# A change to a kernel

A Trainium2 kernel in raw Bass for eight cores. Each change is traced through the code before it is run; then its result is given, and at the end why.

## The inputs

From the reference program:

~~~python
kernel_name = 'mk_seq_preln_d1_jaxref_1024_676e24'
def setup_inputs(seed: int = 0):
    np.random.seed(seed)
    _w = jnp.asarray
    def _L0_attn_setup():
        import jax, jax.numpy as jnp
        import numpy as np
        key = jax.random.key(seed)
        k1, k2, k3 = jax.random.split(key, 3)
        B, S, D, N = (2, 2048, 1024, 16)
        H = D // N
        x = jax.random.normal(k1, (B, S, D), dtype=jnp.float32)
        W_qkv = jax.random.normal(k2, (N, D, 3 * H), dtype=jnp.float32) / np.sqrt(D).astype(np.float32)
        W_out = jax.random.normal(k3, (N, H, D), dtype=jnp.float32) / np.sqrt(D).astype(np.float32)
        return {'x': x, 'W_qkv': W_qkv, 'W_out': W_out}
    _L0_attn_in = _L0_attn_setup()
    def _L0_ffn_setup():
        import jax, jax.numpy as jnp
        import numpy as np
        B, S, D = (4, 2048, 1024)
        N_EXPERTS, EXPERT_SIZE = (16, 256)
        WIDTH = N_EXPERTS * EXPERT_SIZE
        key = jax.random.key(seed)
        k_x, k_w1, k_w2, k_g = jax.random.split(key, 4)
        x = jax.random.normal(k_x, (B, S, D), dtype=jnp.float32)
        w1 = jax.random.normal(k_w1, (D, WIDTH), dtype=jnp.float32) / np.sqrt(D).astype(np.float32)
        b1 = jnp.zeros((WIDTH,), dtype=jnp.float32)
        w2 = jax.random.normal(k_w2, (WIDTH, D), dtype=jnp.float32) / np.sqrt(WIDTH).astype(np.float32)
        b2 = jnp.zeros((D,), dtype=jnp.float32)
        return {'x': x, 'w1': w1, 'b1': b1, 'w2': w2, 'b2': b2}
    _L0_ffn_in = _L0_ffn_setup()
    _d = {
        "L0_attn_x": _L0_attn_in["x"],
        "L0_attn_W_qkv": _L0_attn_in["W_qkv"],
        "L0_attn_W_out": _L0_attn_in["W_out"],
        "L0_ffn_w1": _L0_ffn_in["w1"],
        "L0_ffn_b1": _L0_ffn_in["b1"],
        "L0_ffn_w2": _L0_ffn_in["w2"],
        "L0_ffn_b2": _L0_ffn_in["b2"],
    }
    _x0 = _d["L0_attn_x"]
    _d["L0_attn_x"] = jax.random.normal(jax.random.fold_in(jax.random.key(seed), 1), (8, 2048, 1024), dtype=_x0.dtype)
    del _x0
    return _d
~~~

## The kernel

This version passes the check below.

~~~python
import numpy as np
from contextlib import ExitStack
import concourse.bass as bass
import concourse.mybir as mybir
from concourse.bass_utils import run_bass_kernel_spmd
F32 = mybir.dt.float32
BF16 = mybir.dt.bfloat16
AF = mybir.ActivationFunctionType
ALU = mybir.AluOpType
AP = bass.AP
S = 2048
D = 1024
NH = 16
HD = 64
NPAIR = NH // 2
TC = 16
DC = 8
W1N = 4096
NWW = 32
TF = 512
NG = S // TF
EPS = 1e-5
NEG = -1e10
STEPS = [(qb, j) for qb in range(4) for j in range(4 * qb + 4)]
NST = len(STEPS)
NSTEP = NPAIR * NST
NP = 5
WLAG, FLAG = 4, 7
ORDER = """
    pffff pf pfp ff
    pppp pffff fpfpp pf pfpp ppp pfpp pffpf
    pfff fpfpp pffff ff pfpp pfpfp pfp pfff pp p pf pfpfp
    pfpp pfff ffpfppp pfff pfff pfpf pfp pfp pfpp pp pfp pfpfpf - pfpp pp pppp
""".split()
ORDER = [o.replace("-", "") for o in ORDER]
assert len(ORDER) == NST
FIRST = [sum(o.count("f") for o in ORDER[:i]) for i in range(NST + 1)]
assert FIRST[NST] == 64
def pv_steps():
    out, half = [], 0
    for n in range(NSTEP):
        for _ in range(ORDER[n % NST].count("p") if n > 0 else 0):
            if half < 2 * (n + 1):
                half += 1
                if half % 2 == 0:
                    out.append(n)
    return out + [NSTEP] * (NSTEP - len(out))
PV_STEP = pv_steps()
LAST = [n for n in range(NSTEP) if STEPS[n % NST][1] == 4 * STEPS[n % NST][0] + 3]
def step_cols(n):
    pair, si = divmod(n, NST)
    qb, j = STEPS[si]
    qlo = max(128 * j, 512 * qb)
    return pair, qb, j, qlo, 512 * (qb + 1) - qlo, qlo - 512 * qb
def is_last(n):
    qb, j = STEPS[n % NST]
    return j == 4 * qb + 3
def build_program():
    nc = bass.Bass("TRN2", target_bir_lowering=False)
    x_d = nc.dram_tensor("x", [S, D], F32, kind="ExternalInput")
    wqk_d = nc.dram_tensor("wqk", [NPAIR, 128, DC * 256], F32, kind="ExternalInput")
    wv_d = nc.dram_tensor("wv", [2, 128, DC * 512], F32, kind="ExternalInput")
    wout_d = nc.dram_tensor("wout", [NH, HD, D], F32, kind="ExternalInput")
    w1_d = nc.dram_tensor("w1", [D, W1N], F32, kind="ExternalInput")
    b1_d = nc.dram_tensor("b1", [128, NWW], F32, kind="ExternalInput")
    w2_d = nc.dram_tensor("w2", [W1N, D], F32, kind="ExternalInput")
    b2_d = nc.dram_tensor("b2", [1, D], F32, kind="ExternalInput")
    identf_d = nc.dram_tensor("identf", [128, 128], F32, kind="ExternalInput")
    maskd_d = nc.dram_tensor("maskd", [128, 256], F32, kind="ExternalInput")
    y_d = nc.dram_tensor("y", [S, D], F32, kind="ExternalOutput")
    w1b_d = nc.dram_tensor("w1b", [8, 128, DC * 512], BF16, kind="Internal")
    w2b_d = nc.dram_tensor("w2b", [128, NWW * D], BF16, kind="Internal")
    with ExitStack() as ctx:
        def sb(name, shape, dt):
            return ctx.enter_context(nc.sbuf_tensor(name, shape, dt))
        def sem(name):
            return ctx.enter_context(nc.semaphore(name))
        x_sb = sb("x_sb", [128, TC, D], F32)
        lnf_sb = sb("lnf_sb", [128, DC, S], BF16)
        wstage = sb("wstage", [128, 8, 1024], BF16)
        identb = sb("identb_sb", [128, 128], BF16)
        maskd = sb("maskd_sb", [128, 256], BF16)
        b1c_sb = sb("b1c_sb", [128, NWW], F32)
        ones_sb = sb("ones_sb", [128, 128], BF16)
        with nc.sbuf_tensor("wqk0_sb", [128, DC * 256], BF16) as wqk0_sb:
            pass
        b2_sb = sb("b2_sb", [128, D], F32)
        WBp_sb = sb("WBp_sb", [128, NPAIR, HD], F32)
        with nc.sbuf_tensor("lntm_sb", [128, 4, D], BF16) as lntm_sb:
            pass
        osc_sb = sb("osc_sb", [128, 2, 1024], F32)
        bst_sb = sb("bst_sb", [128, 2, 12], F32)
        bag_sb = sb("bag_sb", [128, 16, 2], F32)
        rsd_sb = sb("rsd_sb", [128, 16, 2], F32)
        r16_sb = sb("r16_sb", [128, 16], F32)
        cst_sb = sb("cst_sb", [128, 2], F32)
        actx = ExitStack()
        def asb(name, shape, dt):
            return actx.enter_context(nc.sbuf_tensor(name, shape, dt))
        v_all = asb("v_all", [128, TC, NPAIR, 192], BF16)
        qpair = asb("qpair", [128, 2, S], BF16)
        with nc.sbuf_tensor("k0_sb", [128, S], BF16):
            with nc.sbuf_tensor("wout_sb", [128, DC, D], BF16) as wout_sb:
                pass
        kpair = asb("kpair", [128, 2, S], BF16)
        p_sb = asb("p_sb", [128, NP, 1024], BF16)
        rec_sb = asb("rec_sb", [128, 512], F32)
        t_sb = asb("t_sb", [128, TC, 128], BF16)
        actx.close()
        w2hi_sb = sb("w2hi_sb", [128, 16, D], BF16)
        h1_sb = sb("h1_sb", [128, NWW, TF], BF16)
        lnf2_sb = sb("lnf2_sb", [128, 2, DC, TF], BF16)
        with nc.psum_tensor([128, 8, 1024], BF16) as arenab:
            pass
        arena = ctx.enter_context(nc.psum_tensor([128, 8, 512], F32))
        AR = 8 * 512
        def bankap(b, n=512, row0=0, rows=128):
            return AP(arena, row0 * AR + b * 512, [[AR, rows], [1, n]])
        def w2ap(ww, col):
            if ww < 16:
                return AP(lnf_sb, ww * D + col, [[16 * D, 128], [1, 512]])
            return AP(w2hi_sb, (ww - 16) * D + col, [[16 * D, 128], [1, 512]])
        def slotap(s, dims):
            return AP(wstage, s * 1024, [[8 * 1024, 128]] + dims)
        x_in = [sem(f"x_in{c}") for c in range(TC)]
        cst_in, mask_in, b1_in = sem("cst_in"), sem("mask_in"), sem("b1_in")
        wout_in = [sem(f"wout_in{i}") for i in range(4)]
        wv_in = [sem(f"wv_in{i}") for i in range(2)]
        wqk0_in = sem("wqk0_in")
        wqk_in = [sem(f"wqk_in{i}") for i in range(4)]
        w1_cast, w2_cast = sem("w1_cast"), sem("w2_cast")
        w1b_in = [sem(f"w1b_in{i}") for i in range(2)]
        w2b_in = [sem(f"w2b_in{i}") for i in range(4)]
        b2_in, y_out = sem("b2_in"), sem("y_out")
        pe_wb, pe_tp, pe_v, pe_qk = sem("pe_wb"), sem("pe_tp"), sem("pe_v"), sem("pe_qk")
        pe_s, pe_fh, pe_f = sem("pe_s"), sem("pe_fh"), sem("pe_f")
        pe_pvh, pe_pv = sem("pe_pvh"), sem("pe_pv")
        pe_f1, pe_f2 = sem("pe_f1"), sem("pe_f2")
        act_qk = sem("act_qk")
        act_rstd, act_lnf, act_v = sem("act_rstd"), sem("act_lnf"), sem("act_v")
        act_p = sem("act_p")
        act_k, act_oc = sem("act_k"), sem("act_oc")
        dve_init, dve_wb, dve_st = sem("dve_init"), sem("dve_wb"), sem("dve_st")
        dve_ln, dve_q = sem("dve_ln"), sem("dve_q")
        dve_oc, dve_t = sem("dve_oc"), sem("dve_t")
        dve_h1, dve_y = sem("dve_h1"), sem("dve_y")
        pool_b2, pool_ones = sem("pool_b2"), sem("pool_ones")
        def sync(e):
            for c in range(TC):
                e.dma_start(
                    x_sb[:, c, :], AP(x_d, c * 128 * D, [[D, 128], [1, D]])
                ).then_inc(x_in[c], 16)
            e.dma_start(b1c_sb[:, :], b1_d.ap()).then_inc(b1_in, 16)
            def w1_load(n):
                e.dma_start(
                    slotap(4 * (n % 2), [[1, DC * 512]]),
                    AP(w1b_d, (n % 8) * 128 * DC * 512, [[DC * 512, 128], [1, DC * 512]]),
                ).then_inc(w1b_in[n % 2], 16)
            e.wait_ge(w1_cast, 16 * 8)
            for n in range(2):
                e.wait_ge(pe_f, 24 + 4 * n)
                w1_load(n)
            e.wait_ge(w2_cast, 16 * 8)
            for i in range(4):
                if i == 2:
                    e.wait_ge(pe_pv, NSTEP)
                buf = lnf_sb if i < 2 else w2hi_sb
                e.dma_start(
                    AP(buf, (i % 2) * 8 * D, [[16 * D, 128], [1, 8 * D]]),
                    AP(w2b_d, i * 8 * D, [[NWW * D, 128], [1, 8 * D]]),
                ).then_inc(w2b_in[i], 16)
            for g in range(NG):
                for n in range(8 * g + 2, min(8 * g + 10, 8 * NG)):
                    e.wait_ge(pe_f1, 4 * (n - 2) + 4)
                    w1_load(n)
                for i in range(8 * g, 8 * g + 8):
                    e.wait_ge(dve_y, i + 1)
                    e.dma_start(
                        AP(y_d, (i // 2) * 128 * D + 512 * (i % 2), [[D, 128], [1, 512]]),
                        x_sb[:, i // 2, 512 * (i % 2):512 * (i % 2) + 512],
                    ).then_inc(y_out, 16)
            e.wait_ge(b1_in, 16)
            for c in range(TC):
                e.wait_ge(x_in[c], 16)
            for i in range(4):
                e.wait_ge(w2b_in[i], 16)
            for i in range(2):
                e.wait_ge(w1b_in[i], 16 * 16)
            e.wait_ge(y_out, 16 * 8 * NG)
        def gpsimd(e):
            e.dma_start(identb[:, :], identf_d.ap()).then_inc(cst_in, 16)
            e.dma_start(
                wqk0_sb[:, :], AP(wqk_d, 0, [[DC * 256, 128], [1, DC * 256]])
            ).then_inc(wqk0_in, 16)
            for h in range(2):
                if h == 1:
                    e.wait_ge(x_in[11], 16)
                    e.dma_start(maskd[:, :], maskd_d.ap()).then_inc(mask_in, 16)
                e.dma_start(
                    slotap(4 * h, [[1, DC * 512]]),
                    AP(wv_d, h * 128 * DC * 512, [[DC * 512, 128], [1, DC * 512]]),
                ).then_inc(wv_in[h], 16)
            e.wait_ge(x_in[TC - 1], 16)
            for k in range(4):
                e.dma_start(
                    wout_sb[:, 2 * k:2 * k + 2, :],
                    AP(wout_d, k * 256 * D, [[D, 128], [128 * D, 2], [1, D]]),
                ).then_inc(wout_in[k], 16)
            e.wait_ge(dve_ln, TC)
            e.memset(
                AP(v_all, 64, [[TC * NPAIR * 192, 128], [192, TC * NPAIR], [1, 64]]), 1.0
            ).then_inc(pool_ones)
            for n in range(1, NPAIR):
                if n <= 4:
                    e.wait_ge(pe_v, TC if n <= 2 else 2 * TC)
                else:
                    e.wait_ge(pe_f, 4 * (n - 4))
                e.dma_start(
                    slotap(2 * ((n - 1) % 4), [[1, DC * 256]]),
                    AP(wqk_d, n * 128 * DC * 256, [[DC * 256, 128], [1, DC * 256]]),
                ).then_inc(wqk_in[(n - 1) % 4], 16)
                if n == 4:
                    e.dma_start(b2_sb[:, :], AP(b2_d, 0, [[0, 128], [1, D]])).then_inc(b2_in, 16)
                if n >= 4:
                    for k in range(2 * n - 8, 2 * n - 6):
                        e.dma_start(
                            AP(w1b_d, k * 128 * DC * 512, [[DC * 512, 128], [512, DC], [1, 512]]),
                            AP(w1_d, 512 * k, [[W1N, 128], [128 * W1N, DC], [1, 512]]),
                        ).then_inc(w1_cast, 16)
                        e.dma_start(
                            AP(w2b_d, 4 * k * D, [[NWW * D, 128], [D, 4], [1, D]]),
                            AP(w2_d, 4 * k * 128 * D, [[D, 128], [128 * D, 4], [1, D]]),
                        ).then_inc(w2_cast, 16)
            e.wait_ge(b2_in, 16)
            for c in range(TC):
                e.wait_ge(dve_ln, TC + 4 * (c // 4) + 4)
                e.tensor_add(x_sb[:, c, :], x_sb[:, c, :], b2_sb[:, :]).then_inc(pool_b2)
            e.wait_ge(cst_in, 16)
            e.wait_ge(mask_in, 16)
            e.wait_ge(w1_cast, 16 * 8)
            e.wait_ge(w2_cast, 16 * 8)
            for i in range(4):
                e.wait_ge(wout_in[i], 16)
            e.wait_ge(wqk0_in, 16)
            for i in range(2):
                e.wait_ge(wv_in[i], 16)
            for i in range(4):
                e.wait_ge(wqk_in[i], 32 if i < 3 else 16)
        def tensor(e):
            def transposes(buf, bank):
                for dc in range(DC):
                    mm = e.transpose(
                        AP(arenab, bank * 1024 + dc * 128, [[2 * AR, 128], [1, 128]]),
                        lntm_sb[:, buf, dc * 128:(dc + 1) * 128], identb[:, :])
                mm.then_inc(pe_tp)
            def ln1_transposes(c):
                e.wait_ge(dve_ln, c + 1)
                if c >= 2:
                    e.wait_ge(act_lnf, c - 1)
                transposes(c % 4, c % 2)
            def v_half(u):
                h, c = divmod(u, TC)
                if c == 0:
                    e.wait_ge(wv_in[h], 16)
                if h == 0:
                    e.wait_ge(act_lnf, c + 1)
                if u >= 4:
                    e.wait_ge(act_v, u - 3)
                for dc in range(DC):
                    mm = e.matmul(
                        bankap(2 + u % 4),
                        lnf_sb[:, dc, c * 128:(c + 1) * 128],
                        AP(wstage, 4 * h * 1024 + dc * 512, [[8 * 1024, 128], [1, 512]]),
                        start=(dc == 0), stop=(dc == DC - 1),
                        skip_group_check=True)
                mm.then_inc(pe_v)
            def qk_first(m):
                ch, dc = divmod(m, DC)
                g, isk = ch // 2, ch % 2
                if m == 0:
                    e.wait_ge(wqk0_in, 16)
                if dc == 0:
                    e.wait_ge(act_lnf, 4 * g + 4)
                if dc == 0 and ch >= 2:
                    e.wait_ge(act_qk, ch - 1)
                mm = e.matmul(
                    bankap(6 + isk),
                    wqk0_sb[:, dc * 256 + isk * 128:dc * 256 + isk * 128 + 128],
                    lnf_sb[:, dc, g * 512:(g + 1) * 512],
                    start=(dc == 0), stop=(dc == DC - 1), skip_group_check=True)
                if dc == DC - 1:
                    mm.then_inc(pe_qk)
            def qk(pair, m):
                g, u = divmod(m, 16)
                turn, dc = u // 8, u % 8
                done = 4 * (pair - 1) + g
                if m == 0:
                    e.wait_ge(wqk_in[(pair - 1) % 4], 16 * ((pair - 1) // 4 + 1))
                if u == 0 and done == 0:
                    e.wait_ge(act_qk, 8)
                elif u == 0:
                    e.wait_ge(dve_q, done)
                    e.wait_ge(act_k, done)
                if u == 8:
                    e.wait_ge(pe_fh, done + 1)
                for isk in range(2):
                    r = 64 * (isk ^ turn)
                    mm = e.matmul(
                        bankap(6 + isk),
                        AP(wstage, r * 8192 + ((pair - 1) % 4) * 2048 + dc * 256 + isk * 128,
                           [[8 * 1024, 64], [1, 128]]),
                        lnf_sb[r:r + 64, dc, g * 512:(g + 1) * 512],
                        start=(u == 0), stop=(u == 15), skip_group_check=True)
                if u == 7:
                    mm.then_inc(pe_fh)
                if u == 15:
                    mm.then_inc(pe_f)
            def score(n):
                pair, qb, j, qlo, w, off = step_cols(n)
                pr, bank = pair % 2, 2 * (n % 2)
                if j == 0 and pair == 0:
                    e.wait_ge(act_qk, 2 * qb + 2)
                elif j == 0:
                    e.wait_ge(dve_q, 4 * (pair - 1) + qb + 1)
                    e.wait_ge(act_k, 4 * (pair - 1) + qb + 1)
                if n >= 2:
                    e.wait_ge(act_p, n - 1)
                for h in range(2):
                    mm = e.matmul(
                        AP(arena, (bank + h) * 512 + off, [[AR, 128], [1, w]]),
                        kpair[h * 64:(h + 1) * 64, pr, j * 128:(j + 1) * 128],
                        qpair[h * 64:(h + 1) * 64, pr, qlo:qlo + w],
                        start=True, stop=True, skip_group_check=True)
                if qlo == 128 * j:
                    if n == 0:
                        e.wait_ge(mask_in, 16)
                    for i in range(2):
                        for h in range(2):
                            mm = e.matmul(
                                AP(arena, (bank + h) * 512 + off + 64 * i, [[AR, 128], [1, 64]]),
                                maskd[h * 64:(h + 1) * 64, 128 * i:128 * i + 128],
                                identb[h * 64:(h + 1) * 64, h * 64:(h + 1) * 64],
                                start=False, stop=True, skip_group_check=True)
                mm.then_inc(pe_s)
            def pv(n, k):
                pair, qb, j, _, w, off = step_cols(n)
                turn = k ^ (n & 1)
                if k == 0:
                    e.wait_ge(act_p, n + 1)
                    if j == 0 and n > 0:
                        e.wait_ge(dve_oc, 4 * pair + qb)
                        e.wait_ge(act_oc, 4 * pair + qb)
                else:
                    e.wait_ge(pe_pvh, n + 1)
                for h in range(2):
                    r = 64 * (h ^ turn)
                    mm = e.matmul(
                        AP(arena, (4 + h) * 512 + off, [[AR, 128], [1, w]]),
                        v_all[r:r + 64, j, pair, 64 * h:64 * h + 128],
                        AP(p_sb, r * NP * 1024 + (n % NP) * 1024 + h * 512,
                           [[NP * 1024, 64], [1, w]]),
                        start=(j == 0 and k == 0), stop=(j == 4 * qb + 3 and k == 1),
                        skip_group_check=True)
                mm.then_inc(pe_pv if k else pe_pvh)
            e.wait_ge(cst_in, 16)
            for c in range(4):
                ln1_transposes(c)
            for m in range(16):
                qk_first(m)
            for u in range(3):
                v_half(u)
            for c in range(4, TC, 2):
                ln1_transposes(c)
                ln1_transposes(c + 1)
                v_half(c - 1)
                v_half(c)
                if c % 4 == 2:
                    for m in range(4 * (c - 2), 4 * (c - 2) + 16):
                        qk_first(m)
            v_half(TC - 1)
            e.wait_ge(dve_init, 1)
            for c in range(TC):
                if c == 12:
                    e.wait_ge(act_lnf, TC)
                    for kc in range(DC):
                        if kc % 2 == 0:
                            e.wait_ge(wout_in[kc // 2], 16)
                        for h in range(2):
                            mm = e.matmul(
                                bankap(h), ones_sb[:, 0:128],
                                wout_sb[:, kc, h * 512:(h + 1) * 512],
                                start=(kc == 0), stop=(kc == DC - 1), skip_group_check=True)
                    mm.then_inc(pe_wb)
                if c == TC - 1:
                    e.wait_ge(dve_wb, 1)
                    score(0)
                v_half(TC + c)
            e.wait_ge(act_v, 2 * TC - 2)
            score(1)
            e.wait_ge(act_v, 2 * TC)
            e.wait_ge(pool_ones, 1)
            half = 0
            for n in range(NSTEP):
                pair, si = divmod(n, NST)
                if n + 2 < NSTEP:
                    score(n + 2)
                m = FIRST[si]
                for what in ORDER[si]:
                    if what == "f":
                        if pair + 1 < NPAIR:
                            qk(pair + 1, m)
                        m += 1
                    elif n > 0 and half < 2 * (n + 1):
                        pv(half // 2, half % 2)
                        half += 1
            for half in range(half, 2 * NSTEP):
                pv(half // 2, half % 2)
            e.wait_ge(dve_oc, 4 * NPAIR)
            e.wait_ge(act_oc, 4 * NPAIR)
            for t in range(4):
                e.wait_ge(dve_ln, TC + t + 1)
                transposes(t, 4 + t)
            for g in range(NG):
                e.wait_ge(act_lnf, TC + 4 * g + 4)
                for ww in range(NWW):
                    n = NWW * g + ww
                    if ww % 4 == 0:
                        e.wait_ge(w1b_in[(n // 4) % 2], 16 * (n // 8 + 1))
                    if n >= 4:
                        e.wait_ge(dve_h1, n - 3)
                    for dc in range(DC):
                        mm = e.matmul(
                            bankap(ww % 4, TF),
                            AP(wstage, 4 * ((n // 4) % 2) * 1024 + dc * 512 + (ww % 4) * 128,
                               [[8 * 1024, 128], [1, 128]]),
                            lnf2_sb[:, g % 2, dc, :],
                            start=(dc == 0), stop=(dc == DC - 1), skip_group_check=True)
                    mm.then_inc(pe_f1)
                    if g + 1 < NG and ww in (16, 18, 20, 22):
                        t = (ww - 16) // 2
                        e.wait_ge(dve_ln, TC + 4 * (g + 1) + t + 1)
                        if t >= 2:
                            e.wait_ge(act_lnf, TC + 4 * (g + 1) + t - 1)
                        transposes(t, 4 + t % 2)
                for i in range(8 * g, 8 * g + 8):
                    c2, dh = (i // 2) % 4, i % 2
                    if i >= 2:
                        e.wait_ge(dve_y, i - 1)
                    for ww in range(NWW):
                        if i == 0 and ww % 8 == 0:
                            e.wait_ge(w2b_in[ww // 8], 16)
                        if i == 8 * g and ww >= 28:
                            e.wait_ge(dve_h1, NWW * g + ww + 1)
                        mm = e.matmul(
                            bankap(6 + dh), h1_sb[:, ww, 128 * c2:128 * c2 + 128],
                            w2ap(ww, 512 * dh),
                            start=(ww == 0), stop=(ww == NWW - 1), skip_group_check=True)
                    mm.then_inc(pe_f2)
        def scalar(e):
            def rstd(k, i0, n, st):
                e.wait_ge(dve_st, st)
                e.activation(
                    AP(rsd_sb, i0 * 2, [[32, 128], [2, n]]),
                    AP(bag_sb, i0 * 2 + 1, [[32, 128], [2, n]]),
                    AF.Ln, bias=cst_sb[:, 0:1])
                e.drain()
                e.activation(
                    AP(rsd_sb, i0 * 2 + 1, [[32, 128], [2, n]]),
                    AP(rsd_sb, i0 * 2, [[32, 128], [2, n]]),
                    AF.Exp, scale=-0.5).then_inc(act_rstd)
            def lnf_evict(idx, dst, bank):
                e.wait_ge(pe_tp, idx + 1)
                e.activation(
                    dst, AP(arenab, bank * 1024, [[2 * AR, 128], [128, 8], [1, 128]]),
                    AF.Identity).then_inc(act_lnf)
            def ln1_evict(c):
                lnf_evict(c, lnf_sb[:, :, c * 128:c * 128 + 128], c % 2)
            def v_evict(u):
                h, c = divmod(u, TC)
                e.wait_ge(pe_v, u + 1)
                e.activation(
                    AP(v_all, c * NPAIR * 192 + 4 * h * 192,
                       [[TC * NPAIR * 192, 128], [192, 4], [128, 2], [1, HD]]),
                    AP(arena, (2 + u % 4) * 512, [[AR, 128], [128, 4], [64, 2], [1, HD]]),
                    AF.Identity).then_inc(act_v)
            def qk_evict(ch):
                dst = kpair if ch % 2 else qpair
                g = ch // 2
                e.wait_ge(pe_qk, ch + 1)
                e.activation(
                    dst[:, 0, g * 512:(g + 1) * 512], bankap(6 + ch % 2), AF.Identity
                ).then_inc(act_qk)
            e.wait_ge(dve_init, 2)
            e.activation(cst_sb[:, 1:2], cst_sb[:, 0:1], AF.Ln)
            for i in range(2):
                rstd(i, 2 * i, 2, 2 * i + 2)
                ln1_evict(2 * i)
                ln1_evict(2 * i + 1)
            rstd(2, 4, 2, 6)
            qk_evict(0)
            qk_evict(1)
            for u in range(3):
                v_evict(u)
            for c in range(4, TC, 2):
                ln1_evict(c)
                ln1_evict(c + 1)
                v_evict(c - 1)
                if c + 2 < TC:
                    rstd(c // 2 + 1, c + 2, 2, c + 4)
                v_evict(c)
                if c % 4 == 2:
                    qk_evict((c - 2) // 2)
                    qk_evict((c - 2) // 2 + 1)
            v_evict(TC - 1)
            for c in range(TC):
                v_evict(TC + c)
            def k_evict(pair, g):
                e.wait_ge(pe_f, 4 * (pair - 1) + g + 1)
                e.activation(
                    kpair[:, pair % 2, g * 512:(g + 1) * 512], bankap(7), AF.Identity
                ).then_inc(act_k)
            def o_copy(ep):
                e.wait_ge(pe_pv, LAST[ep] + 1)
                if ep >= 2:
                    e.wait_ge(dve_t, ep - 1)
                e.activation(
                    osc_sb[:, ep % 2, 512:1024], bankap(5), AF.Identity).then_inc(act_oc)
            for n in range(NSTEP + 2):
                if n < NSTEP:
                    _, _, _, _, w, off = step_cols(n)
                    e.wait_ge(pe_s, n + 1)
                    if n >= NP:
                        e.wait_ge(pe_pv, n - NP + 1)
                    e.activation(
                        AP(p_sb, (n % NP) * 1024, [[NP * 1024, 128], [512, 2], [1, w]]),
                        AP(arena, 2 * (n % 2) * 512 + off, [[AR, 128], [512, 2], [1, w]]),
                        AF.Exp, scale=0.125).then_inc(act_p)
                for ep in range(4 * NPAIR):
                    if PV_STEP[LAST[ep]] == n - 1:
                        o_copy(ep)
                pair, si = divmod(n - 1, NST)
                if 0 <= pair < NPAIR - 1:
                    for g in range(FIRST[si] // 16, FIRST[si + 1] // 16):
                        k_evict(pair + 1, g)
            for g in range(NG):
                rstd(8 + g, 4 * (g % 2), 4, TC + 4 * g + 4)
                for t in range(4):
                    lnf_evict(
                        TC + 4 * g + t, lnf2_sb[:, g % 2, :, t * 128:t * 128 + 128],
                        4 + t if g == 0 else 4 + t % 2)
        def vector(e):
            def stats(src, idx):
                pb = idx % 2
                e.drain()
                e.bn_stats(bst_sb[:, pb, 0:6], x_sb[:, src, 0:512])
                e.bn_stats(bst_sb[:, pb, 6:12], x_sb[:, src, 512:1024])
                e.drain()
                e.bn_aggr(bag_sb[:, idx, :], bst_sb[:, pb, :]).then_inc(dve_st)
            def normalize(k, src, idx, buf, used):
                if used > 0:
                    e.wait_ge(pe_tp, used)
                e.drain()
                e.wait_ge(act_rstd, k + 1)
                e.tensor_scalar(
                    lntm_sb[:, buf, :], x_sb[:, src, :],
                    bag_sb[:, idx, 0:1], rsd_sb[:, idx, 1:2],
                    op0=ALU.subtract, op1=ALU.mult).then_inc(dve_ln)
            def q_evict(pair, g):
                e.wait_ge(pe_f, 4 * (pair - 1) + g + 1)
                e.tensor_copy(
                    qpair[:, pair % 2, g * 512:(g + 1) * 512], bankap(6)).then_inc(dve_q)
            def o_copy(ep):
                e.wait_ge(pe_pv, LAST[ep] + 1)
                e.tensor_copy(osc_sb[:, ep % 2, 0:512], bankap(4)).then_inc(dve_oc)
            def o_weights(ep):
                pair, qb = divmod(ep, 4)
                e.drain()
                e.wait_ge(act_oc, ep + 1)
                e.transpose(rec_sb[0:64, :], osc_sb[64:128, ep % 2, 0:512])
                e.transpose(rec_sb[64:128, :], osc_sb[0:64, ep % 2, 512:1024])
                e.drain()
                e.reciprocal(r16_sb[:, :], AP(rec_sb, 0, [[512, 128], [32, 16]]))
                e.drain()
                e.tensor_mul(
                    r16_sb[:, :], r16_sb[:, :],
                    AP(WBp_sb, pair * HD + 16 * qb, [[NPAIR * HD, 128], [1, 16]]))
                e.drain()
                e.transpose(rec_sb[:, :], AP(r16_sb, 0, [[16, 128], [1, 16], [0, 32]]))
            def o_finish(ep):
                pair, qb = divmod(ep, 4)
                e.drain()
                for h in range(2):
                    for par in range(2):
                        e.tensor_mul(
                            AP(t_sb, par * 64 * TC * 128 + h * 64 + 16 * qb,
                               [[TC * 128, 64], [128, TC], [1, 16]]),
                            AP(osc_sb, h * 64 * 2048 + (ep % 2) * 1024 + h * 512 + par,
                               [[2048, 64], [2, TC], [32, 16]]),
                            AP(rec_sb, h * 64 * 512 + par, [[512, 64], [2, TC], [32, 16]]))
                e.drain()
                xs = AP(x_sb, 128 * pair + 16 * qb, [[TC * D, 128], [D, TC], [64, 2], [1, 16]])
                e.tensor_add(
                    xs, xs,
                    AP(t_sb, 16 * qb, [[TC * 128, 128], [128, TC], [64, 2], [1, 16]]),
                ).then_inc(dve_t)
            e.memset(ones_sb[:, :], 1.0).then_inc(dve_init)
            e.memset(cst_sb[:, 0:1], EPS).then_inc(dve_init)
            for i in range(8):
                for c in (2 * i, 2 * i + 1):
                    e.wait_ge(x_in[c], 16)
                    stats(c, c)
                for c in (2 * i, 2 * i + 1):
                    normalize(i, c, c, c % 4, c - 3)
            e.wait_ge(pe_wb, 1)
            for h in range(2):
                cp = e.tensor_copy(
                    WBp_sb[64 * h:64 * h + 64, :, :],
                    AP(arena, 64 * h * AR + 64 * h, [[AR, 64], [128, NPAIR], [1, HD]]))
            cp.then_inc(dve_wb)
            for n in range(NSTEP + 8):
                pair, si = divmod(n, NST)
                for ep in range(4 * NPAIR):
                    if PV_STEP[LAST[ep]] == n:
                        o_copy(ep)
                if pair + 1 < NPAIR:
                    for g in range(FIRST[si] // 16, FIRST[si + 1] // 16):
                        q_evict(pair + 1, g)
                for ep in range(4 * NPAIR):
                    if PV_STEP[LAST[ep]] + WLAG == n:
                        o_weights(ep)
                    if PV_STEP[LAST[ep]] + FLAG == n:
                        o_finish(ep)
            for t in range(4):
                stats(t, t)
            for t in range(4):
                normalize(8, t, t, t, TC)
            e.wait_ge(b1_in, 16)
            for g in range(NG):
                i0 = 4 * ((g + 1) % 2)
                for ww in range(NWW):
                    e.wait_ge(pe_f1, NWW * g + ww + 1)
                    e.tensor_scalar(
                        h1_sb[:, ww, :], bankap(ww % 4, TF), b1c_sb[:, ww:ww + 1], 0.0,
                        op0=ALU.add, op1=ALU.max).then_inc(dve_h1)
                    if g + 1 < NG:
                        if ww in (1, 3, 5, 7):
                            t = ww // 2
                            stats(4 * (g + 1) + t, i0 + t)
                        if ww in (11, 12, 13, 14):
                            t = ww - 11
                            normalize(9 + g, 4 * (g + 1) + t, i0 + t, t, TC + 4 * g + 4)
                for i in range(8 * g, 8 * g + 8):
                    c, dh = i // 2, i % 2
                    e.wait_ge(pe_f2, i + 1)
                    if dh == 0:
                        e.wait_ge(pool_b2, c + 1)
                    e.tensor_add(
                        x_sb[:, c, 512 * dh:512 * dh + 512], bankap(6 + dh),
                        x_sb[:, c, 512 * dh:512 * dh + 512]).then_inc(dve_y)
        with nc.Block() as block:
            block.sync(sync)
            block.gpsimd(gpsimd)
            block.tensor(tensor)
            block.vector(vector)
            block.scalar(scalar)
    return nc
def kernel(L0_attn_x, L0_attn_W_qkv, L0_attn_W_out, L0_ffn_w1, L0_ffn_b1,
           L0_ffn_w2, L0_ffn_b2):
    x = np.ascontiguousarray(np.asarray(L0_attn_x, dtype=np.float32))
    wqkv = np.ascontiguousarray(np.asarray(L0_attn_W_qkv, dtype=np.float32))
    wqk = np.ascontiguousarray(
        wqkv[:, :, :128].reshape(NPAIR, 2, DC, 128, 2, HD).transpose(0, 3, 2, 4, 1, 5)
    ).reshape(NPAIR, 128, DC * 256)
    wv = np.ascontiguousarray(
        wqkv[:, :, 128:].reshape(2, NH // 2, DC, 128, HD).transpose(0, 3, 2, 1, 4)
    ).reshape(2, 128, DC * 512)
    wout = np.ascontiguousarray(np.asarray(L0_attn_W_out, dtype=np.float32))
    w1 = np.ascontiguousarray(np.asarray(L0_ffn_w1, dtype=np.float32))
    b1 = np.ascontiguousarray(np.asarray(L0_ffn_b1, dtype=np.float32).reshape(NWW, 128).T)
    w2 = np.ascontiguousarray(np.asarray(L0_ffn_w2, dtype=np.float32))
    b2 = np.ascontiguousarray(np.asarray(L0_ffn_b2, dtype=np.float32)).reshape(1, -1)
    identf = np.eye(128, dtype=np.float32)
    maskd = np.triu(np.full((128, 128), NEG, dtype=np.float32), 1).reshape(2, 64, 128)
    maskd = np.concatenate([np.concatenate([maskd[0], maskd[1]], axis=1)] * 2, axis=0)
    nc = build_program()
    in_maps = []
    for b in range(8):
        in_maps.append({
            "x": np.ascontiguousarray(x[b]),
            "wqk": wqk, "wv": wv, "wout": wout, "w1": w1, "b1": b1,
            "w2": w2, "b2": b2, "identf": identf, "maskd": maskd,
        })
    res = run_bass_kernel_spmd(nc, in_maps, core_ids=list(range(8)))
    out = np.stack([np.asarray(r["y"]) for r in res.results], axis=0)
    return out
~~~

## The check

Each version is built for the chip and then run in the instruction-level simulator with its race detector on. The run must end, and the outputs must be finite and agree with the reference within bounds. A version can fail by a data race, a semaphore race, a deadlock, NaN or inf, wrong values, a read of memory that it has not written, or a refusal by the build. The simulator fills memory that was never written with NaN and refuses most reads of bytes that still belong to an earlier tile.

## Change 1, to the kernel above

~~~diff
--- before.py
+++ after.py
@@ -26,6 +26,7 @@
 NSTEP = NPAIR * NST
 NP = 5
 WLAG, FLAG = 4, 7
+STATS0 = {14: (0, 0), 15: (1, 0), 16: (2, 0), 17: (3, 0), 18: (0, 1), 26: (1, 1), 27: (2, 1), 28: (3, 1)}
 ORDER = """
     pffff pf pfp ff
     pppp pffff fpfpp pf pfpp ppp pfpp pffpf
@@ -90,6 +91,7 @@
             pass
         osc_sb = sb("osc_sb", [128, 2, 1024], F32)
         bst_sb = sb("bst_sb", [128, 2, 12], F32)
+        bst0_sb = sb("bst0_sb", [128, 4, 18], F32)
         bag_sb = sb("bag_sb", [128, 16, 2], F32)
         rsd_sb = sb("rsd_sb", [128, 16, 2], F32)
         r16_sb = sb("r16_sb", [128, 16], F32)
@@ -586,23 +588,30 @@
                     AP(WBp_sb, pair * HD + 16 * qb, [[NPAIR * HD, 128], [1, 16]]))
                 e.drain()
                 e.transpose(rec_sb[:, :], AP(r16_sb, 0, [[16, 128], [1, 16], [0, 32]]))
-            def o_finish(ep):
+            def o_scale(ep, c0, nc_):
                 pair, qb = divmod(ep, 4)
                 e.drain()
                 for h in range(2):
                     for par in range(2):
                         e.tensor_mul(
-                            AP(t_sb, par * 64 * TC * 128 + h * 64 + 16 * qb,
-                               [[TC * 128, 64], [128, TC], [1, 16]]),
-                            AP(osc_sb, h * 64 * 2048 + (ep % 2) * 1024 + h * 512 + par,
-                               [[2048, 64], [2, TC], [32, 16]]),
-                            AP(rec_sb, h * 64 * 512 + par, [[512, 64], [2, TC], [32, 16]]))
-                e.drain()
-                xs = AP(x_sb, 128 * pair + 16 * qb, [[TC * D, 128], [D, TC], [64, 2], [1, 16]])
+                            AP(t_sb, par * 64 * TC * 128 + c0 * 128 + h * 64 + 16 * qb,
+                               [[TC * 128, 64], [128, nc_], [1, 16]]),
+                            AP(osc_sb, h * 64 * 2048 + (ep % 2) * 1024 + h * 512 + 2 * c0 + par,
+                               [[2048, 64], [2, nc_], [32, 16]]),
+                            AP(rec_sb, h * 64 * 512 + 2 * c0 + par,
+                               [[512, 64], [2, nc_], [32, 16]]))
+            def o_add(ep, c0, nc_):
+                pair, qb = divmod(ep, 4)
+                e.drain()
+                xs = AP(x_sb, c0 * D + 128 * pair + 16 * qb,
+                        [[TC * D, 128], [D, nc_], [64, 2], [1, 16]])
                 e.tensor_add(
                     xs, xs,
-                    AP(t_sb, 16 * qb, [[TC * 128, 128], [128, TC], [64, 2], [1, 16]]),
+                    AP(t_sb, c0 * 128 + 16 * qb, [[TC * 128, 128], [128, nc_], [64, 2], [1, 16]]),
                 ).then_inc(dve_t)
+            def stats0(t, part):
+                lo, hi = ((0, 512), (512, 896), (896, D))[part]
+                e.bn_stats(bst0_sb[:, t, 6 * part:6 * part + 6], x_sb[:, t, lo:hi])
             e.memset(ones_sb[:, :], 1.0).then_inc(dve_init)
             e.memset(cst_sb[:, 0:1], EPS).then_inc(dve_init)
             for i in range(8):
@@ -628,12 +637,23 @@
                 for ep in range(4 * NPAIR):
                     if PV_STEP[LAST[ep]] + WLAG == n:
                         o_weights(ep)
-                    if PV_STEP[LAST[ep]] + FLAG == n:
-                        o_finish(ep)
+                    if PV_STEP[LAST[ep]] + FLAG == n and ep < 4 * NPAIR - 1:
+                        o_scale(ep, 0, TC)
+                        o_add(ep, 0, TC)
+                if pair == NPAIR - 1 and si in STATS0:
+                    stats0(*STATS0[si])
+            o_scale(4 * NPAIR - 1, 0, 4)
+            o_add(4 * NPAIR - 1, 0, 4)
+            e.drain()
             for t in range(4):
-                stats(t, t)
+                stats0(t, 2)
+            e.drain()
+            for t in range(4):
+                e.bn_aggr(bag_sb[:, t, :], bst0_sb[:, t, :]).then_inc(dve_st)
+            o_scale(4 * NPAIR - 1, 4, TC - 4)
             for t in range(4):
                 normalize(8, t, t, t, TC)
+            o_add(4 * NPAIR - 1, 4, TC - 4)
             e.wait_ge(b1_in, 16)
             for g in range(NG):
                 i0 = 4 * ((g + 1) % 2)
~~~

### Trace

1. The diff, in order.
   - `STATS0` maps step `si` to (tile t, part).
   - `bst0_sb` is [128,4,18] F32, 288 bytes per partition.
   - `o_finish` splits into `o_scale(ep, c0, nc_)` (osc_sb and rec_sb into t_sb) and `o_add` (t_sb into x_sb, inc `dve_t`).
   - `stats0` runs bn_stats over columns 0:512, 512:896 or 896:1024.
   - The loop finishes eps 0..30 and issues `stats0` in pair 7.
   - The tail finishes ep 31 for tiles 0..3, takes part 2, aggregates with `dve_st`, scales tiles 4..15, normalizes tiles 0..3, then adds tiles 4..15.

2. Are columns 0:896 final at `si` 14? The running count of p in ORDER is 1,2,4,4,8,9,12,13,16,19,22,24,25,28,29,29,32,35,37,38,40,41,42,45,48,49,53,54,55,57,59,61,64,66,68,71,71,74,76,80. Step 0 issues none, so after step n `half` is 80*pair + P(si) - 1. Ep 27 has LAST=279 and needs half 560, which is reached at n=280. Its add therefore comes at 287, while the first `stats0` comes at 294. Pairs 0..6 fill columns 0:896 exactly, so the values are final.

3. Is ep 27's add drained before that read? The VectorE page says program order alone does not make a same-engine read-after-write safe. Ep 28 has LAST=283 and needs half 568, so P=9 at n=285. `o_weights(28)` at 289 issues `e.drain()` several times, between 287 and 294.

4. The nearest add before n=294 is ep 28's at 292, with no drain between. It writes `128 * pair + 16 * qb`, which is columns 896..911 and 960..975 of each tile. `stats0` part 0 reads 0:512 and part 1 reads 512:896, so the bytes are disjoint. Could bounding ranges be compared instead? In the passing code ACT's `v_evict` fills v_all around the gaps that Pool memsets with no mutual wait, which would fail under bounding ranges. Ep 29 (PV 292) adds at 299 and ep 30 (PV 305) at 312, again in columns 896 and up.

5. Coverage of bst0_sb: keys 14..17 give part 0 for t=0..3; keys 18, 26, 27, 28 give part 1 for t=0..3; the tail gives part 2. All 18 floats of each t are written before bn_aggr, with `e.drain()` directly before. Counts are 512, 384 and 128. Equal weighting in bn_aggr would give wrong values. The Trainium skill does not say how the record is laid out; each bn_stats yields 6 values, and a record carrying counts makes unequal parts combine properly. This stays a small unknown.

6. Ep 31: PV_STEP is 320, since half 640 lies beyond step 319. o_copy is at 320 and o_weights at 324; the old finish at 327 is skipped and comes after the loop. `o_scale(31,0,4)` begins with a drain, covering rec_sb's final transpose and ep 30's t_sb read. `o_add` drains, then a drain precedes the part 2 stats. Ep 31's columns 944..959 and 1008..1023 of tiles 0..3 are therefore in the statistics.

7. Access patterns for c0=4, nc_=12: osc columns 2*c0+par+2*11+32*15 reach 511 at most. The t_sb offset 4*128 with 12 tiles ends at tile 15, and x_sb likewise. The tensor_mul inputs both start at partition h*64, the same quadrant. Steps in dim 0 are still one row.

8. Semaphores. `dve_st`: 16 + 4 = 20, matching `TC + 4 * g + 4` at g=0; the later stats add 4 per g as before. `dve_t`: 31 increments in the loop, then 2. The last wait is `ep - 1` = 30 for ep 31, met by eps 0..29 (ep 29 adds at 299). No wait counts the additional increment. ACT's rstd(8) needs only dve_st 20, issued before the second `o_scale`, so normalize's `act_rstd` wait of 9 closes no cycle.

9. lntm_sb was released, so osc_sb takes its address: 4*1024*2 = 8192 bytes against 2*1024*4 = 8192. Normalizing buffers 2 and 3 overwrites osc half 1, which holds ep 31. Is that half still needed? `o_scale(31, 4, TC - 4)` reads it beforehand, and normalize issues `e.drain()` before its tensor_scalar. The late `o_add` reads only t_sb and x_sb.

10. t_sb must now survive past the `dve_ln` signals. From the base of the closed stack: v_all 0..49152, qpair to 57344, kpair to 65536, p_sb to 75776, rec_sb to 77824, t_sb to 81920. Afterwards w2hi_sb is 0..32768, h1_sb to 65536, lnf2_sb buffer 0 to 73728, buffer 1 to 81920. ACT's g=0 evictions, released by `dve_ln` 17..20, fill buffer 0, inside p_sb. Buffer 1 covers t_sb, but its eviction needs transposes that wait for dve_ln 21 and more. Those come from normalize(9), whose drain follows the late add. The w2hi DMA and h1 writes stay below 65536.

11. Pool waits for dve_ln 20 and then adds b2 into tiles 0..3, while the late `o_add` may still run on tiles 4..15. The tiles are disjoint. Pool's tile 4 waits for dve_ln 24, signalled after the late add and a drain. The stats of tile 4 at ww=1 start with `e.drain()` too.

12. bag_sb 0..3 and rsd_sb 0..3 are rewritten as before. Earlier DVE readers precede many drains, and ACT writes rsd_sb only after dve_st 20.

13. Space per partition: 65536+32768+16384+256+512+128+256+4096+2048+8192+96+288+128+128+64+8 = 130888. With 81920 that is 212808. The limit is (224-16) KiB, about 208 KiB, leaving very little; 32-byte rounding of cst_sb takes 24 bytes more. The temporary wout_sb ends at 57344+4096+16384 = 77824, below 81920. It fits unless the allocator rounds coarsely to 128 bytes, which no printed line indicates.

14. Weighing: no race, missing wait or stale read turned up. The riskiest new access is the late `o_add` reading t_sb after the dve_ln releases, closed by `lnf2_sb[:, g % 2, ...]` selecting buffer 0 for g=0 and by normalize(9)'s drain before buffer 1 is touched. Remaining doubts are the very small space margin and unequal counts in bn_aggr. The forecast is that the version passes.

Verdict before the run: it passes the check (chance of passing: 88 in 100).

### Result

The version passed the check. It also gave the right result on a Trainium2 chip.

## Why change 1 passed

A near version read memory that it had not written, or went out of bounds:

~~~text
RuntimeError: Attempt to read data for sbuf tensor osc_sb (id: 17) accessed memory that's potentially conflicting with
  - lntm_sb (line 90, 
~~~

From that version to this one:

~~~diff
--- before.py
+++ after.py
@@ -589,5 +589,5 @@
                 e.drain()
                 e.transpose(rec_sb[:, :], AP(r16_sb, 0, [[16, 128], [1, 16], [0, 32]]))
-            def o_finish(ep, c0, nc_):
+            def o_scale(ep, c0, nc_):
                 pair, qb = divmod(ep, 4)
                 e.drain()
@@ -601,4 +601,6 @@
                             AP(rec_sb, h * 64 * 512 + 2 * c0 + par,
                                [[512, 64], [2, nc_], [32, 16]]))
+            def o_add(ep, c0, nc_):
+                pair, qb = divmod(ep, 4)
                 e.drain()
                 xs = AP(x_sb, c0 * D + 128 * pair + 16 * qb,
@@ -637,8 +639,10 @@
                         o_weights(ep)
                     if PV_STEP[LAST[ep]] + FLAG == n and ep < 4 * NPAIR - 1:
-                        o_finish(ep, 0, TC)
+                        o_scale(ep, 0, TC)
+                        o_add(ep, 0, TC)
                 if pair == NPAIR - 1 and si in STATS0:
                     stats0(*STATS0[si])
-            o_finish(4 * NPAIR - 1, 0, 4)
+            o_scale(4 * NPAIR - 1, 0, 4)
+            o_add(4 * NPAIR - 1, 0, 4)
             e.drain()
             for t in range(4):
@@ -647,7 +651,8 @@
             for t in range(4):
                 e.bn_aggr(bag_sb[:, t, :], bst0_sb[:, t, :]).then_inc(dve_st)
+            o_scale(4 * NPAIR - 1, 4, TC - 4)
             for t in range(4):
                 normalize(8, t, t, t, TC)
-            o_finish(4 * NPAIR - 1, 4, TC - 4)
+            o_add(4 * NPAIR - 1, 4, TC - 4)
             e.wait_ge(b1_in, 16)
             for g in range(NG):
~~~

The easiest place to break is the storage `osc_sb` shares with `lntm_sb`, whose `with` block closes just before `osc_sb` is allocated. Both occupy 8192 bytes per partition. The last ep, 31, uses `ep % 2` = 1, bytes 4096 to 8191, and those are `lntm_sb` buffers 2 and 3. `normalize(8, t, t, t, TC)` writes these for t = 2 and 3.

The line that keeps this right is `o_scale(4 * NPAIR - 1, 4, TC - 4)`, placed before that loop. It is the last read of `osc_sb`, and each normalize issues `e.drain()` before its `tensor_scalar` writes. The late `o_add` reads only `t_sb` and `x_sb`.

The near version ran `o_finish(4 * NPAIR - 1, 4, TC - 4)`, scale and add together, after the normalize loop. Its `tensor_mul` then read `osc_sb` bytes that `lntm_sb` had taken, and the message names exactly those two tensors. The rule that most reads of bytes another tensor has overwritten are refused comes from the check, and this refusal from the message; the overlap comes from the code.

Leaving the add late is sound. `t_sb` lies at 77824 to 81920 of the reused region, and for g = 0 `lnf2_sb[:, g % 2, ...]` fills only 65536 to 73728. Pool's first four additions touch tiles 0 to 3, while the late add touches tiles 4 to 15.

The trace in hindsight. The forecast was right. Step 9 decided it: it found that normalizing buffers 2 and 3 overwrites half 1 of `osc_sb`, and that the second scale reads it first. Step 10 closed the matching risk for `t_sb`. Two points rested on unseen behaviour: step 5, how `bn_aggr` combines counts 512, 384 and 128, and step 13, allocator rounding with 212808 bytes of about 208 KiB used. The pass settles both for this kernel, and the chip's right result supports the unequal parts there too. Step 4's reading that disjoint bytes inside overlapping ranges are not a race also agrees with the pass.

To carry over. When a tail computation is split so that part runs after another stage starts, list each buffer the late part reads and check whether a tensor sharing those bytes has been written by then. Keep reads of the shared buffer before that write, and defer only work on storage that is still intact.
